# A change to a kernel

A Trainium2 kernel in raw Bass. Each change is traced through the code before it is run; then its result is given, and at the end why.

## The inputs

From the reference program:

~~~python
kernel_name = 'mk_macaron_d1_jaxref_r8_d0baf5'
~~~

The reference program's inputs, by name, type and shape:

~~~text
L0_attn_x: float32 [4, 1024, 128]
L0_attn_w_q12: float32 [128, 256]
L0_attn_w_k12: float32 [128, 256]
L0_attn_w_v: float32 [128, 128]
L0_attn_lambda_q1: float32 [128]
L0_attn_lambda_k1: float32 [128]
L0_attn_lambda_q2: float32 [128]
L0_attn_lambda_k2: float32 [128]
L0_ffn_Wr: float32 [8, 128]
L0_ffn_br: float32 [8]
L0_ffn_W1: float32 [8, 512, 128]
L0_ffn_b1: float32 [8, 512]
L0_ffn_W2: float32 [8, 128, 512]
L0_ffn_b2: float32 [8, 128]
L0_ffn_gamma: float32 [128]
L0_ffn_beta: float32 [128]
~~~

## The kernel

This version passes the check below. Parts that the changes do not touch are left out, as marked.

~~~python
import concourse.bass as bass
from concourse import mybir
from contextlib import ExitStack
F32 = mybir.dt.float32
F32R = mybir.dt.float32r
I32 = mybir.dt.int32
ALU = mybir.AluOpType
ACT = mybir.ActivationFunctionType
AX_X = mybir.AxisListType.X
PE, DVE, ACTE = mybir.EngineType.PE, mybir.EngineType.DVE, mybir.EngineType.Activation
P = 128
class Steps:
# ... lines 13 to 18 left out
def macaron_kernel(nc, x_in, w_q12, w_k12, w_v, lq1, lk1, lq2, lk2, Wr, br, W1, b1, W2, b2, gamma, beta, out):
    BATCHES, S, D = x_in.shape
    E, F, _ = W1.shape
    TB = S // P
# ... lines 23 to 25 left out
    PAIRS = 2 * TB
    GB = BATCHES // 2
    GN = GB * S
# ... lines 29 to 43 left out
    with ctx:
        def sb(name, cols, dt=F32, parts=P):
            return ctx.enter_context(nc.sbuf_tensor(name, [parts, cols], dt))
        def sem(name):
            return ctx.enter_context(nc.semaphore(name))
        banks = ctx.enter_context(nc.psum_tensor("banks", [P, 8 * 512], F32))
        def bank(i, a=0, b=512):
            return banks[:, i * 512 + a:i * 512 + b]
# ... lines 52 to 81 left out
        GT = GN // P
# ... lines 83 to 91 left out
        sum_r = sb("sum_r", TB * D)
        xnTh, xnTl = sb("xnTh", S, F32R), sb("xnTl", S, F32R)
        xh, xl = xnTh[:, 0:2 * P], xnTl[:, 0:2 * P]
        tgtT = sum_r
# ... lines 96 to 98 left out
        p1 = [scratch[:, i * S:(i + 1) * S] for i in range(3)]
        p2 = [scratch[:, (3 + i) * S:(4 + i) * S] for i in range(2)]
# ... lines 101 to 109 left out
        zb = sb("zb", PAIRS * D)
# ... lines 111 to 114 left out
        cmp1, after, found = zb[:, 0:E * GT], lent(PAIRS * E), lent(PAIRS)
# ... lines 116 to 120 left out
        zs = [zb, scratch[:, free:free + PAIRS * D], scratch[:, free + PAIRS * D:free + 2 * PAIRS * D], scratch[:, 0:PAIRS * D]]
        free += 2 * PAIRS * D
        sums = [sum_r] + [scratch[:, free + i * TB * D:free + (i + 1) * TB * D] for i in range(BATCHES - 1)]
        nb = sb("nb", 2 * TB)
        l1, l2 = sb("l1", TB), sb("l2", TB)
# ... lines 126 to 128 left out
        (router_loaded, router_ready, w_loaded, small_loaded, masks_made, pool_step, dve_step, wT_ps, w_half, w1_sb, w2_sb, wr_ps,
         lam_in, lam_ps, lam_exp, ln_stats, ln_rstd, rows_ready, rows_copied, tgtT_ps, tgtT_sb, logits_ps, lg_read,
         gap_ready, gap_exp, cnt_ready, prefix_ps, slots_ready, table_ready, pads_sent,
         xT_ps, xh_ready, xl_ready, h_ps, h_sb, hT_ps, hT_sb, y_ps, y_sb,
         z_used, xn_ready, xnT_ps, xnTh_sb, xnTl_sb, qkT_ps, qkT_sb, M_ps, M_sb, xm_ps, xmh_sb, xml_sb,
         s_ps, nb_ready, p_ready, diff_ready, dT_ps, dT_sb, oT_ps, oT_sb, o_ps, values_added, beta_added,
         ss_ready, so_ready, weighted, token_added, scaled, gained, merged, x_done, stored) = (sem(n) for n in (
            "router_loaded", "router_ready", "w_loaded", "small_loaded", "masks_made", "pool_step", "dve_step", "wT_ps", "w_half",
            "w1_sb", "w2_sb", "wr_ps", "lam_in", "lam_ps", "lam_exp", "ln_stats", "ln_rstd", "rows_ready",
            "rows_copied", "tgtT_ps", "tgtT_sb", "logits_ps", "lg_read", "gap_ready", "gap_exp", "cnt_ready",
            "prefix_ps", "slots_ready", "table_ready", "pads_sent", "xT_ps", "xh_ready",
            "xl_ready", "h_ps", "h_sb", "hT_ps", "hT_sb", "y_ps", "y_sb", "z_used", "xn_ready",
            "xnT_ps", "xnTh_sb", "xnTl_sb", "qkT_ps", "qkT_sb", "M_ps", "M_sb", "xm_ps", "xmh_sb", "xml_sb",
            "s_ps", "nb_ready", "p_ready", "diff_ready", "dT_ps", "dT_sb", "oT_ps", "oT_sb", "o_ps",
            "values_added", "beta_added", "ss_ready", "so_ready", "weighted", "token_added", "scaled", "gained", "merged", "x_done", "stored"))
# ... lines 144 to 182 left out
        def expert_offset(eng, table, step, s):
            _, values = nc.values_load_multi_w_load_instructions(
                table[0:1, s:s + 1], engines=[eng], min_val=0, max_val=(E - 1) * step,
                skip_runtime_bounds_check_because="VectorE clamps the table to the last expert")
            return values[0]
        def sent(T, r):
            return 16 * -(-(T - r) // RING)
        def y_gone(T):
            r = T % RING
            return (y_written[r], sent(T, r)) if T - RING < SLOTS else (y_sent[r], sent(T, r) - sent(SLOTS, r))
        N_SMALL = 10
        GROUPS = TB // QG
        Y_BEHIND = 12
        FIND_AT = (8, GSLOTS + 1)
        GATHER_AT = GSLOTS + 1
        MERGE_AT = GATHER_AT + 9
        MERGING = dict(zip(range(6), [1] * 6)) | {9: 2, 10: 2, 11: 2, 12: 1, 13: 2, 14: 2, 16: 1, 17: 1, 18: 1, 19: 1, 20: 2, 21: 2, 22: 1}
        STATS_AT, TURN_AT = 1, 9
# ... lines 201 to 206 stand in the diff
            eng.sem_inc(went_by, 1)
        block = ctx.enter_context(nc.Block())
        @block.sync
        def _(sp):
            for b in range(BATCHES):
                sp.dma_start(x[:, b * TB * D:(b + 1) * TB * D], x_v[b]).then_inc(x_loaded[b], 16)
            sp.dma_start(raw1.rearrange("f (g d) -> f g d", d=D), W1.rearrange("e (c f) d -> f (e c) d", f=P)).then_inc(w_loaded, 16)
            sp.dma_start(raw2.rearrange("d (e f) -> d e f", e=E), W2.rearrange("e d f -> d e f")).then_inc(w_loaded, 16)
            sp.dma_start(qkw[:, 0:2 * D], w_q12).then_inc(small_loaded, 16)
            sp.dma_start(qkw[:, 2 * D:4 * D], w_k12).then_inc(small_loaded, 16)
            sp.dma_start(wv[:, :], w_v).then_inc(small_loaded, 16)
            for i, l in enumerate((lq1, lk1, lq2, lk2)):
# ... lines 219 to 228 left out
            def group_ready(p, g):
                sp.wait_ge(table_ready, 2 * p + g + 1)
                sp.wait_ge(pads_sent, 16 * (2 + E * (2 * p + g + 1)))
                for par in range(2):
                    sp.wait_ge(rows_sent[par], 16 * PAIRS * (2 * p + g + 1))
# ... lines 234 to 268 left out
            sp.wait_ge(dT_ps, TB * BATCHES)
            for s in range(SLOTS):
# ... lines 271 to 277 left out
                if s == GSLOTS + 10:
                    all_sent(0)
                    for b in range(GB):
                        sp.dma_start(zs[b][:, :], results_v[b]).then_inc(zs_loaded[b], 16)
            all_sent(1)
            for b in range(GB, BATCHES):
# ... lines 284 to 289 left out
        def _(pool):
# ... lines 291 to 311 left out
            def rstd(n):
                wait_apart(pool, (ln_stats, n + 1))
                steps.then(pool.tensor_scalar(rs[n % LN], mv[n % LN][:, :, 1], EPS, 0.0, ALU.add, ALU.add))
                steps.then(pool.tensor_tensor(rs[n % LN], rs[n % LN], nhalf[:, :], ALU.pow))
                steps.then(pool.tensor_tensor(nm[n % LN], mv[n % LN][:, :, 0], rs[n % LN], ALU.mult))
                pool.tensor_scalar(nm[n % LN], nm[n % LN], -1.0, 0.0, ALU.mult, ALU.add).then_inc(ln_rstd, 1)
# ... lines 318 to 321 left out
            def scatter(p, b, pieces=range(2 * TB)):
                if pieces[0] == 0:
                    wait_apart(pool, (slots_ready, BATCHES * p + b + 1), (rows_copied, BATCHES * p + b + 1))
                for i in pieces:
                    j, k = i // 2, i % 2
                    pool.indirect_dma_start(rows[b // GB], bass.IndirectOffsetOnAxis(slot_v[:, b, j, k:k + 1], 0),
                                            rows_of(p, b)[:, j, k, :], None).then_inc(rows_sent[b % 2], 16)
            def gather(b, pieces):
                for i in pieces:
                    j, k = i // 2, i % 2
                    if i == 0:
                        wait_apart(pool, (found_rows, b + 1))
                    if i % TB == 0 and b:
                        wait_apart(pool, (z_used, 2 * b + i // TB - 1))
                    pool.indirect_dma_start(zb[:, i * D:(i + 1) * D], None, yrows[b // GB],
                                            bass.IndirectOffsetOnAxis(slot[:, b * PAIRS + i:b * PAIRS + i + 1], 0)).then_inc(z_loaded[i // TB], 16)
# ... lines 338 to 347 left out
            def value_scale(b, g):
                pool.wait_ge(ss_ready, GROUPS * b + g + 1)
                part = slice(g * QG, (g + 1) * QG)
                steps.then(pool.tensor_scalar(so[:, part], ss[:, part], OUT_GAIN / D, OUT_GAIN * EPS, ALU.mult, ALU.add))
                steps.then(pool.tensor_tensor(so[:, part], so[:, part], nhalf[:, 0:QG], ALU.pow))
                pool.tensor_tensor(so[:, part], so[:, part], r1[:, part], ALU.mult).then_inc(so_ready, 1)
            def merge_add(b):
                pool.wait_ge(scaled, b)
                rb = sum_r[:, :].rearrange("p (j d) -> p j d", j=TB)
# ... lines 357 to 359 left out
                pool.tensor_tensor(xb, xb, sum_r[:, :], ALU.add).then_inc(merged, 1)
# ... lines 361 to 363 left out
            def gain(b):
                pool.wait_ge(scaled, BATCHES + b)
                rb = sums[b][:, :].rearrange("p (j d) -> p j d", j=TB)
                pool.tensor_tensor(rb, rb, gammab[:, :].unsqueeze(1).broadcast_to([P, TB, D]), ALU.mult).then_inc(gained, 1)
            for b in range(BATCHES):
                rstd(b)
            for b in range(GB):
                scatter(0, b)
            for s in range(SLOTS):
                wait_apart(pool, (y_sb, s + 1))
                if s < 2 * PAIRS:
                    scatter(0, GB + s // PAIRS, range(s % PAIRS, s % PAIRS + 1))
                if 2 * PAIRS <= s < 2 * PAIRS + BATCHES:
                    add_beta(0, s - 2 * PAIRS)
                if s == GATHER_AT:
                    all_written(0)
                if GATHER_AT <= s < GATHER_AT + 2 * PAIRS:
                    i = s - GATHER_AT
                    gather(i // PAIRS, range(i % PAIRS, i % PAIRS + 1))
                if s in (MERGE_AT + 12, MERGE_AT + 22):
                    rstd(BATCHES + (s - MERGE_AT - 12) // 10)
# ... lines 385 to 416 stand in the diff
                    i = s - PLACED_AT
                    scatter(1, BATCHES - 1, range(i, i + 1))
                if s in (GSLOTS + 1, GSLOTS + 2, GSLOTS + 3, GSLOTS + 4):
                    add_beta(1, s - GSLOTS - 1)
                if s in (LAST_AT + 4, LAST_AT + 8):
                    add_tokens((s - LAST_AT) // 4 - 1)
                if s in (LAST_AT + 15, LAST_AT + 25):
                    rstd(4 * BATCHES + (s - LAST_AT - 15) // 10)
                if s in (LAST_AT + 19, LAST_AT + 29):
                    gain((s - LAST_AT - 19) // 10)
            for b in range(GB, BATCHES):
                add_tokens(b)
            rstd(4 * BATCHES + 2)
            rstd(4 * BATCHES + 3)
            gain(2)
        @block.scalar
        def _(act):
# ... lines 434 to 442 left out
            def normalise(dst, src, n, tiles=range(TB)):
                act.wait_ge(ln_rstd, n + 1)
                for j in tiles:
                    ins = act.activation(dst(j), src[:, j * D:(j + 1) * D], ACT.Identity, scale=rs[n % LN][:, j:j + 1], bias=nm[n % LN][:, j:j + 1])
                return ins
            def make_rows(p, b, n, tiles=range(TB)):
                if p:
                    act.wait_ge(rows_sent[b % 2], 16 * PAIRS * (BATCHES // 2 + b // 2))
                ins = normalise(lambda j: rows_of(p, b)[:, j, 0, 0:D], x[:, b * TB * D:(b + 1) * TB * D], n, tiles)
                if tiles[-1] == TB - 1:
                    ins.then_inc(rows_ready, 1)
            def make_xn(b, n, tiles=range(TB)):
                ins = normalise(lambda j: xn[b % 2][:, j * D:(j + 1) * D], x[:, b * TB * D:(b + 1) * TB * D], n, tiles)
                if tiles[-1] == TB - 1:
                    ins.then_inc(xn_ready, 1)
            def copy_rows(p, b):
                act.wait_ge(rows_ready, BATCHES * p + b + 1)
                rb = rows_of(p, b)[:, :, 0, 0:D]
                act.activation(rows_of(p, b)[:, :, 1, 0:D], rb, ACT.Copy)
                act.activation(tgt[:, b * TB * D:(b + 1) * TB * D].rearrange("p (j d) -> p j d", j=TB), rb, ACT.Copy).then_inc(rows_copied, 1)
            def copy_tgtT(a, i):
                act.wait_ge(tgtT_ps, 2 * a + i + 1)
                act.activation(tgtT[:, i * 512:(i + 1) * 512], bank(rows_bank(a)), ACT.Copy).then_inc(tgtT_sb, 1)
            def gap(a):
                act.wait_ge(gap_ready, a + 1)
                act.activation(ex[:, :], ex[:, :], ACT.Exp).then_inc(gap_exp, 1)
# ... lines 469 to 479 left out
            def relu_last(p, s):
# ... lines 481 to 486 left out
                act.activation(hT[:, k * F + c * P:k * F + (c + 1) * P], hT_at(k, c), ACT.Relu,
                               bias=biases[:, c:][:, bass.ds(at, 1)], scale=1.0).then_inc(h_rest, 1)
# ... lines 489 to 495 left out
            def copy_xnT(b):
                act.wait_ge(xnT_ps, b + 1)
                act.activation(xnTh[:, :], banks[:, 4 * 512:6 * 512], ACT.Copy).then_inc(xnTh_sb, 1)
            def copy_xm(b):
                for m in range(4):
                    act.wait_ge(xm_ps, 4 * b + m + 1)
                    act.activation(xmh[:, m * 512:(m + 1) * 512], bank(m), ACT.Copy).then_inc(xmh_sb, 1)
            def dT_copy(b, i):
                act.wait_ge(dT_ps, TB * b + i + 1)
                if b and i % QG == 0:
                    act.wait_ge(oT_ps, GROUPS * (b - 1) + i // QG + 1)
                act.activation(dT[i // QG].rearrange("p (k q) -> p k q", k=TB)[:, :, (i % QG) * P:(i % QG + 1) * P],
                               banks[:, 4 * 512:6 * 512].rearrange("p (k q) -> p k q", k=TB), ACT.Copy).then_inc(dT_sb, 1)
            def o_copy(b, g):
                act.wait_ge(oT_ps, GROUPS * b + g + 1)
                act.activation(oT[g], bank(6), ACT.Copy).then_inc(oT_sb, 1)
            def squares(b, g):
                act.wait_ge(o_ps, GROUPS * b + g + 1)
                for q in range(QG):
                    i = g * QG + q
                    ins = act.activation(oT[g][:, q * D:(q + 1) * D], bank(o_bank(b, g), q * P, (q + 1) * P), ACT.Square,
# ... lines 517 to 568 stand in the diff
                for j in tiles:
                    c = (f * TB + j) * 2
                    ins = act.activation(sums[f][:, j * D:(j + 1) * D], zs[f][:, 2 * j * D:(2 * j + 1) * D], ACT.Copy, scale=wts[:, c:c + 1])
                if tiles[-1] == TB - 1:
                    ins.then_inc(weighted, 1)
            def rescale(f, tiles):
                ins = normalise(lambda j: sums[f][:, j * D:(j + 1) * D], sums[f], 4 * BATCHES + f, tiles)
                if tiles[-1] == TB - 1:
                    ins.then_inc(scaled, 1)
            def turned_rows(p, b, n):
                make_rows(p, b, n)
                for i in range(2):
                    copy_tgtT(BATCHES * p + b, i)
                copy_rows(p, b)
# ... lines 583 to 585 left out
            for b in range(BATCHES):
                turned_rows(0, b, b)
                gap(b)
                if b == 0:
                    weights(range(E))
                if b == 1:
                    act.wait_ge(lam_ps, 1)
                    act.activation(lame[:, :], bank(5, 0, 2), ACT.Exp).then_inc(lam_exp, 1)
            n = BATCHES + 1
            act.wait_ge(table_ready, 2)
            for s in range(-2, SLOTS):
                step(0, s)
                if MERGE_AT + 25 <= s < MERGE_AT + 29:
                    j = 2 * (s - MERGE_AT - 25)
                    make_xn(0, n, range(j, j + 2))
            copy_xnT(0)
            copy_xm(0)
# ... lines 603 to 606 left out
            dT_copy(b, TB - 1)
            o_copy(b, 1)
            squares(b, 1)
            for s in range(-2, SLOTS):
                step(1, s)
                if s in (STATS_AT + 6, STATS_AT + 7):
                    j = 4 * (s - STATS_AT - 6)
                    make_rows(1, b, n, range(j, j + 4))
                if s in (TURN_AT, TURN_AT + 2):
                    copy_tgtT(a, (s - TURN_AT) // 2)
                if s == TURN_AT + 3:
                    copy_rows(1, b)
                if s == CHOOSE_AT + 3:
                    gap(a)
                if s == GSLOTS - 1:
                    act.wait_ge(table_ready, 4)
                for f in range(GB):
# ... lines 624 to 626 left out
                    scale = s - LAST_AT - 18 - 10 * f
                    if 0 <= scale < 2:
                        rescale(f, range(4 * scale, 4 * scale + 4))
            for f in range(GB, BATCHES):
# ... lines 631 to 633 left out
        def _(pe):
# ... lines 635 to 657 left out
            def turn_rows(a, i):
                pe.wait_ge(rows_ready, a + 1)
                if i:
                    pe.wait_ge(tgtT_sb, 2 * a + 1)
                elif a:
                    pe.wait_ge(tgtT_sb, 2 * a)
                    if rows_bank(a) == 7:
                        pe.wait_ge(slots_ready, a)
                for j in range(4):
                    ins = pe.transpose(bank(rows_bank(a), j * P, (j + 1) * P), rows_of(*divmod(a, BATCHES))[:, 4 * i + j, 0, 0:D], ident[:, :])
                ins.then_inc(tgtT_ps, 1)
            def logits(a):
                pe.wait_ge(tgtT_sb, 2 * a + 2)
                if a:
                    pe.wait_ge(slots_ready, a)
                lo = bank(7, 0, G).rearrange("p (e t) -> p e t", e=E)
                for j in range(TB):
                    ins = pe.matmul(lo[:, :, j], tgtT[:, j * P:(j + 1) * P], wrT[:, :], start=True, stop=True)
# ... lines 676 to 681 stand in the diff
                r = T % RING
                pe.wait_ge(xt_loaded[r], 16 * (T // RING + 1))
                if T:
                    pe.wait_ge(xl_ready, T)
                pe.transpose(bank(0, 0, P), xt_v[:, r, 0:D], ident[:, :]).then_inc(xT_ps, 1)
            def first(T, at):
                k = T % 2
                pe.wait_ge(xl_ready, T + 1)
                if T >= 2:
                    pe.wait_ge(h_sb, T - 1)
                three(bank(2 + k), xh[:, k * P:(k + 1) * P], xl[:, k * P:(k + 1) * P],
                      w1h[:, bass.ds(at, F)], w1l[:, bass.ds(at, F)]).then_inc(h_ps, 1)
            def turn_h(T):
# ... lines 695 to 727 left out
                if b:
                    pe.wait_ge(dT_sb, TB * b - 2)
                for t in range(TB):
                    ins = pe.transpose(bank(4 + t // 4, (t % 4) * P, (t % 4 + 1) * P), xn[b % 2][:, t * D:(t + 1) * D], ident[:, :])
                ins.then_inc(xnT_ps, 1)
            def multiply_M(b):
                pe.wait_ge(xnTh_sb, b + 1)
                pe.wait_ge(xnTl_sb, b + 1)
                for m in range(4):
                    if b:
                        pe.wait_ge(p_ready, 2 * TB * b - 1 + m // 2)
                    c, h = slice((m // 2) * D, (m // 2 + 1) * D), slice((m % 2) * 512, (m % 2 + 1) * 512)
# ... lines 740 to 745 stand in the diff
                        c, k = slice(m * S + i * P, m * S + (i + 1) * P), slice(h * 512, (h + 1) * 512)
                        ins = three(bank(2 * m + h), xmh[:, c], xml[:, c], xnTh[:, k], xnTl[:, k])
                    ins.then_inc(s_ps, 1)
            def turn(b, i):
                t = TB * b + i
# ... lines 751 to 756 stand in the diff
            def values(b, g, half):
                if half == 0:
                    pe.wait_ge(dT_sb, TB * b + (g + 1) * QG)
                    if GROUPS * b + g:
                        pe.wait_ge(values_added, GROUPS * b + g)
                for k in range(half * TB // 2, (half + 1) * TB // 2):
                    ins = pe.matmul(bank(6), xn[b % 2][:, k * D:(k + 1) * D], dT[g][:, k * QG * P:(k + 1) * QG * P],
                                    start=(k == 0), stop=(k == TB - 1))
                if half:
                    ins.then_inc(oT_ps, 1)
            def multiply_Wv(b, g):
                pe.wait_ge(oT_sb, GROUPS * b + g + 1)
                if o_bank(b, g) == 7:
                    pe.wait_ge(slots_ready, BATCHES + b)
                for q in range(QG):
                    ins = pe.matmul(bank(o_bank(b, g), q * P, (q + 1) * P), oT[g][:, q * P:(q + 1) * P], wv[:, :], start=True, stop=True)
                ins.then_inc(o_ps, 1)
# ... lines 774 to 808 stand in the diff
            for i in range(2):
                turn_rows(0, i)
            for b in range(BATCHES):
                logits(b)
                prefix(b)
                if b == 0:
                    weights(range(E))
                if b == 1:
                    pe.wait_ge(lam_in, 1)
                    pe.matmul(bank(5, 0, 2), ones[:, :], lamp[:, :], start=True, stop=True).then_inc(lam_ps, 1)
                    pe.wait_ge(small_loaded, 16 * N_SMALL)
                    for m in range(4):
                        ins = pe.transpose(bank(4, m * D, (m + 1) * D), qkw[:, m * D:(m + 1) * D], ident[:, :])
                    ins.then_inc(qkT_ps, 1)
                if b + 1 < BATCHES:
                    for i in range(2):
                        turn_rows(b + 1, i)
# ... lines 826 to 838 left out
            multiply_M(0)
# ... lines 840 to 842 left out
            turn(b, TB - 1)
            for half in range(2):
                values(b, 1, half)
# ... lines 846 to 848 left out
            for s in range(-2, SLOTS + 1):
                if s in (TURN_AT, TURN_AT + 2):
                    turn_rows(a, (s - TURN_AT) // 2)
# ... lines 852 to 854 left out
                if s == TURN_AT + 3:
                    logits(a)
                if s == CHOOSE_AT + 3:
                    prefix(a)
        @block.vector
        def _(dve):
# ... lines 861 to 882 left out
            def linked(ins):
                ins.then_inc(dve_step, 1)
                steps.n += 1
                wait_apart(dve, (dve_step, steps.n))
            def tile_stats(st, src, tiles=range(TB)):
                for j in tiles:
# ... lines 889 to 896 left out
            def sum_tile(j):
                return sum_r[:, j * D:(j + 1) * D]
            def x_stats(b, n):
                if n:
                    dve.wait_ge(ln_stats, n)
                linked(tile_stats(st_x, x_tile(b)))
                batch_stats(st_x, n)
            def read_logits(a):
                dve.wait_ge(logits_ps, a + 1)
                dve.tensor_tensor(by_expert(lg), bank(7, 0, G).rearrange("p (e t) -> p e t", e=E), over_tiles(brb), ALU.add).then_inc(lg_read, 1)
            def choose(a):
                dve.wait_ge(lg_read, a + 1)
                for m, oh in ((m1, oh1), (m2, oh2)):
                    steps.then(dve.tensor_reduce(m[:, :], by_tile(lg), AX_X, ALU.max))
                    steps.then(dve.tensor_tensor(by_tile(eq), by_tile(lg), over_experts(m), ALU.is_equal))
                    yield
                    steps.then(dve.tensor_tensor(eq[:, :], eq[:, :], first[:, :], ALU.mult))
                    steps.then(dve.tensor_reduce(kk[:, :], by_tile(eq), AX_X, ALU.max))
                    yield
                    steps.then(dve.tensor_tensor(by_tile(oh), by_tile(eq), over_experts(kk), ALU.is_equal))
                    if oh is oh1:
                        steps.then(dve.scalar_tensor_tensor(lg[:, :], oh1[:, :], -3.0e38, lg[:, :], ALU.mult, ALU.add))
                        yield
                dve.tensor_tensor(cnt[:, :], oh1[:, :], oh2[:, :], ALU.add).then_inc(cnt_ready, 1)
                dve.tensor_tensor(ex[:, :], m2[:, :], m1[:, :], ALU.subtract).then_inc(gap_ready, 1)
                yield
            def place(a, b):
                par, p = b % 2, a // BATCHES
                if p:
                    dve.wait_ge(rows_sent[par], 16 * PAIRS * (a // 2))
# ... lines 927 to 943 left out
                sf = slotf[:, b * PAIRS:(b + 1) * PAIRS]
                sv = sf.rearrange("p (t k) -> p t k", k=2)
                for k, oh in enumerate((oh1, oh2)):
# ... lines 947 to 949 left out
                dve.tensor_copy(slot[:, b * PAIRS:(b + 1) * PAIRS], sf).then_inc(slots_ready, 1)
                yield
            def at_once(pieces):
                for _ in pieces:
                    pass
            def route(p, b):
                read_logits(BATCHES * p + b)
                at_once(choose(BATCHES * p + b))
                at_once(place(BATCHES * p + b, b))
            def table(g):
# ... lines 960 to 987 left out
            def find(b):
                mine = slotf[:, b * PAIRS:(b + 1) * PAIRS]
                past = after.rearrange("p (i e) -> p i e", e=E)[:, :, 1:E]
                steps.then(dve.tensor_tensor(past, mine.unsqueeze(2).broadcast_to([P, PAIRS, E - 1]),
                                             base[:, 1:E].unsqueeze(1).broadcast_to([P, PAIRS, E - 1]), ALU.is_ge))
                yield
                g = b // GB
                steps.then(dve.tensor_tensor(past, past, shift[:, g * E:(g + 1) * E - 1].unsqueeze(1).broadcast_to([P, PAIRS, E - 1]), ALU.mult))
# ... lines 996 to 998 left out
                dve.wait_ge(rows_sent[b % 2], 16 * PAIRS * (b // GB + 1))
                dve.tensor_tensor(slot[:, b * PAIRS:(b + 1) * PAIRS], found[:, :], mine, ALU.add).then_inc(found_rows, 1)
# ... lines 1001 to 1034 left out
            def first_result(b, tiles, z, r):
                for j in tiles:
# ... lines 1037 to 1039 left out
            def second_result(b, tiles, z, r):
                for j in tiles:
# ... lines 1042 to 1044 left out
            def merge_tiles(b, tiles):
                h = tiles[0] * 2 // TB
                dve.wait_ge(z_loaded[h], 16 * TB * (b + 1))
                steps.then(first_result(b, tiles, zb, sum_r))
                second_result(b, tiles, zb, sum_r).then_inc(z_used, 1)
                dve.wait_ge(z_used, 2 * b + h + 1)
                return tile_stats(st_r, sum_tile, tiles)
            def center(n, r, tiles=range(TB)):
                dve.wait_ge(ln_stats, n + 1)
                for j in tiles:
# ... lines 1055 to 1057 left out
            def add_centered(b, n, r, tiles=range(TB)):
                dve.wait_ge(ln_rstd, n + 1)
                for j in tiles:
# ... lines 1061 to 1063 left out
            def first_merge(n):
                pairs = [range(j, j + 2) for j in range(0, TB, 2)]
                for h in range(2):
                    half = pairs[h * len(pairs) // 2:(h + 1) * len(pairs) // 2]
                    dve.wait_ge(z_loaded[h], 16 * TB)
                    for t in half:
                        steps.then(first_result(0, t, zb, sum_r))
                        yield
                    for t in half:
                        ins = second_result(0, t, zb, sum_r)
# ... lines 1074 to 1077 left out
                    for t in half:
                        ins = tile_stats(st_r, sum_tile, t)
                        if t is pairs[-1]:
                            linked(ins)
# ... lines 1082 to 1084 left out
                for t in pairs:
                    center(n, sum_r, t)
                    yield
                dve.wait_ge(beta_added, 1)
                for t in pairs:
                    steps.then(add_centered(0, n, sum_r, t))
                    yield
                for t in pairs:
                    ins = tile_stats(st_x, x_tile(0), t)
                    if t is pairs[-1]:
                        linked(ins)
# ... lines 1096 to 1098 left out
            def last_route(n):
                b, a = BATCHES - 1, 2 * BATCHES - 1
                add_values(b, 1)
                yield
                for t in (range(0, TB // 2), range(TB // 2, TB)):
                    ins = tile_stats(st_x, x_tile(b), t)
                    if t[-1] == TB - 1:
                        linked(ins)
# ... lines 1107 to 1109 left out
            def last_sums(b, n):
# ... lines 1111 to 1116 left out
                for t in pairs:
                    ins = tile_stats(st_r, lambda j: sums[b][:, j * D:(j + 1) * D], t)
                    if t is pairs[-1]:
                        linked(ins)
# ... lines 1121 to 1132 left out
            def xnT_rest(b):
                dve.wait_ge(xnTh_sb, b + 1)
                dve.tensor_tensor(xnTl[:, :], banks[:, 4 * 512:6 * 512], xnTh[:, :].bitcast(F32), ALU.subtract).then_inc(xnTl_sb, 1)
            def xm_rest(b):
                for m in range(4):
                    h = slice(m * 512, (m + 1) * 512)
                    dve.wait_ge(xmh_sb, 4 * b + m + 1)
                    dve.tensor_tensor(xml[:, h], bank(m), xmh[:, h].bitcast(F32), ALU.subtract).then_inc(xml_sb, 1)
            def add_values(b, g):
                dve.wait_ge(so_ready, GROUPS * b + g + 1)
                for q in range(QG):
                    i = g * QG + q
                    xi = x_tile(b)(i)
                    ins = dve.scalar_tensor_tensor(xi, bank(o_bank(b, g), q * P, (q + 1) * P), so[:, i:i + 1], xi, ALU.mult, ALU.add)
                ins.then_inc(values_added, 1)
                dve.wait_ge(values_added, GROUPS * b + g + 1)
            def attention(b, n):
                def maxima(i):
                    for m in range(2):
                        c = slice(2 * i + m, 2 * i + m + 1)
                        dve.wait_ge(s_ps, 2 * (TB * b + i) + m + 1)
                        dve.tensor_reduce(nb[:, c], banks[:, 2 * m * 512:(2 * m + 2) * 512], AX_X, ALU.max, negate=True).then_inc(nb_ready, 1)
                def difference(i):
                    c = slice(i, i + 1)
                    dve.wait_ge(p_ready, 2 * (TB * b + i) + 2)
                    if i % QG == QG - 1:
                        dve.reciprocal(r1[:, i - QG + 1:i + 1], l1[:, i - QG + 1:i + 1])
                    steps.then(dve.reciprocal(r2[:, c], l2[:, c]))
                    steps.then(dve.tensor_scalar(cc[:, c], l1[:, c], r2[:, c], nlam[:, 0:1], ALU.mult, ALU.mult))
                    pp = p1[(TB * b + i) % 3]
                    dve.scalar_tensor_tensor(pp, p2[i % 2], cc[:, c], pp, ALU.mult, ALU.add).then_inc(diff_ready, 1)
                last, after = b > 0, b < BATCHES - 1
# ... lines 1165 to 1200 stand in the diff
                x_stats(b, b)
            router_weights()
            for b in range(2, BATCHES):
                dve.wait_ge(x_loaded[b], 16)
                x_stats(b, b)
            for b in range(BATCHES):
                route(0, b)
                if b == 0:
                    small_weights()
                    weights(range(E))
                if b == 1:
                    at_once(table(0))
                    minus_lambda()
                    dve.wait_ge(qkT_ps, 1)
                    dve.tensor_copy(qkwT[:, :], bank(4)).then_inc(qkT_sb, 1)
            at_once(table(1))
# ... lines 1217 to 1222 left out
            for s in range(-2, SLOTS + 1):
                step(0, s)
                for g in range(GB):
                    if FIND_AT[g] <= s < FIND_AT[g] + 4 * GB:
                        next(finding[GB * g + (s - FIND_AT[g]) // 4])
                for _ in range(MERGING.get(s - MERGE_AT, 0)):
                    next(merging, None)
            at_once(merging)
            xnT_rest(0)
# ... lines 1232 to 1237 left out
            choosing, placing, tabling = choose(a), place(a, BATCHES - 1), table(1)
            ending = [last_sums(b, n + 1 + b) for b in range(BATCHES)]
            adding = [last_add(b) for b in range(BATCHES)]
            for s in range(-2, SLOTS + 1):
# ... lines 1242 to 1244 left out
                if s == TURN_AT + 3:
                    read_logits(a)
# ... lines 1247 to 1254 left out
                for f in range(GB):
# ... lines 1256 to 1259 left out
            for f in range(GB):
                at_once(adding[f])
            at_once(ending[2])
            at_once(ending[3])
            center(n + BATCHES, sums[BATCHES - 1])
            at_once(adding[2])
# ... lines 1266 to 1271 left out
def kernel(**inputs):
# ... lines 1273 to 1282 left out
    for i, (shape, dtype) in enumerate(_OUTS):
# ... lines 1284 to 1288 left out
~~~

## The check

Each version is built for the chip and then run in the instruction-level simulator with its race detector on. The run must end, and the outputs must be finite and agree with the reference within bounds. A version can fail by a data race, a semaphore race, a deadlock, NaN or inf, wrong values, a read of memory that it has not written, or a refusal by the build. The simulator fills memory that was never written with NaN and refuses most reads of bytes that still belong to an earlier tile.

## Change 1, to the kernel above

~~~diff
--- before.py
+++ after.py
@@ -201,6 +201,10 @@
         CHOOSE_AT = TURN_AT + 4
         PLACED_AT = CHOOSE_AT + 7
         LAST_AT = GSLOTS + 6
+        def halves_of(tiles):
+            return range(tiles * TB // 2, (tiles + 1) * TB // 2)
+        def choose_tile(b):
+            return 0 if b == BATCHES - 1 else 2
         def wait_apart(eng, *waits):
             for sem, v in waits:
                 eng.wait_ge(sem, v)
@@ -385,32 +389,35 @@
             all_written(1)
             n = BATCHES + 2
             for b in range(BATCHES):
-                if b > 1:
-                    scatter(1, b - 2, range(TB))
-                if b < BATCHES - 1:
+                last, after = b > 0, b < BATCHES - 1
+                if b == BATCHES - 1:
+                    scatter(1, b - 3, range(10, PAIRS))
+                if after:
                     rstd(n)
                     n += 1
+                if last:
+                    value_scale(b - 1, 1)
+                    rstd(n)
+                    n += 1
+                if after:
                     merge_add(b + 1)
-                if b:
-                    value_scale(b - 1, 1)
-                if b < 2:
-                    gather(b + 2, range(TB))
-                if b > 1:
-                    scatter(1, b - 2, range(TB, 2 * TB))
-                for _ in range((b > 0) + (b < BATCHES - 1)):
+                    if b < 2:
+                        gather(b + 2, range(4))
                     rstd(n)
                     n += 1
                 if b < 2:
-                    gather(b + 2, range(TB, 2 * TB))
+                    gather(b + 2, range(4, PAIRS))
+                if b == 2:
+                    scatter(1, b - 2, range(10))
+                if b == BATCHES - 1:
+                    scatter(1, b - 2)
                 value_scale(b, 0)
-            scatter(1, BATCHES - 2, range(6))
             value_scale(BATCHES - 1, 1)
             assert n == 4 * BATCHES - 1
             for s in range(SLOTS):
                 send(s)
-                if s % 2 and s < 20:
-                    i = 6 + s // 2
-                    scatter(1, BATCHES - 2, range(i, i + 1))
+                if s < PAIRS:
+                    scatter(1, BATCHES - 2, range(s, s + 1))
                 if s == STATS_AT + 3:
                     rstd(n)
                 if PLACED_AT <= s < PLACED_AT + 2 * TB:
@@ -517,52 +524,63 @@
                                          scale=r1[:, i:i + 1], accum_out=ss[:, i:i + 1])
                 ins.then_inc(ss_ready, 1)
             def attention(b, n):
-                def probabilities(i):
+                def probabilities(i, m):
                     t = TB * b + i
-                    for m, (pp, ll) in enumerate(((p1[t % 3], l1), (p2[t % 2], l2))):
-                        act.wait_ge(nb_ready, 2 * t + m + 1)
-                        if m == 0 and t >= 3:
-                            act.wait_ge(dT_ps, t - 2)
-                        if m == 1 and t >= 2:
-                            act.wait_ge(diff_ready, t - 1)
-                        act.activation(pp, banks[:, 2 * m * 512:(2 * m + 2) * 512], ACT.Exp,
-                                       bias=nb[:, 2 * i + m:2 * i + m + 1], scale=1.0,
-                                       accum_out=ll[:, i:i + 1]).then_inc(p_ready, 1)
+                    pp, ll = ((p1[t % 3], l1), (p2[t % 2], l2))[m]
+                    act.wait_ge(nb_ready, 2 * t + m + 1)
+                    if m == 0 and t >= 3:
+                        act.wait_ge(dT_ps, t - 2)
+                    if m == 1 and t >= 2:
+                        act.wait_ge(diff_ready, t - 1)
+                    act.activation(pp, banks[:, 2 * m * 512:(2 * m + 2) * 512], ACT.Exp,
+                                   bias=nb[:, 2 * i + m:2 * i + m + 1], scale=1.0,
+                                   accum_out=ll[:, i:i + 1]).then_inc(p_ready, 1)
                 last, after = b > 0, b < BATCHES - 1
                 a = BATCHES + b - 1
                 for i in range(TB):
                     if b == 0 and i == 0:
                         for r in range(RING):
                             act.wait_ge(y_written[r], sent(SLOTS, r))
-                    probabilities(i)
+                    if last and i == 2:
+                        o_copy(b - 1, 1)
+                    if i == TB - 1:
+                        if last:
+                            copy_tgtT(a, 0)
+                        o_copy(b, 0)
+                        dT_copy(b, i - 2)
+                        if after:
+                            make_xn(b + 1, n + after + last, halves_of(1))
+                    probabilities(i, 0)
+                    if after and i == TB - 1:
+                        copy_xnT(b + 1)
+                    probabilities(i, 1)
                     if last and i == 0:
                         dT_copy(b - 1, TB - 1)
                     if last and i == 2:
-                        o_copy(b - 1, 1)
-                    if after and i == 2:
-                        normalise(lambda j: sum_r[:, j * D:(j + 1) * D], sum_r, n).then_inc(scaled, 1)
-                    if last and i == 3:
                         squares(b - 1, 1)
-                    if i >= 2:
+                    if 2 <= i < TB - 1:
                         dT_copy(b, i - 2)
-                    if last and i == 5:
-                        make_rows(1, b - 1, n + after)
+                    if b > 1 and i == 1:
+                        copy_rows(1, b - 2)
+                    if b > 1 and i == choose_tile(b) + 1:
+                        gap(a - 1)
+                    if after and i in (2, 3):
+                        ins = normalise(lambda j: sum_r[:, j * D:(j + 1) * D], sum_r, n, halves_of(i - 2))
+                        if i == 3:
+                            ins.then_inc(scaled, 1)
+                    if last and i in (4, 5):
+                        make_rows(1, b - 1, n + after, halves_of(i - 4))
                     if after and i == 6:
-                        make_xn(b + 1, n + after + last)
-                    if last and i == 6:
-                        copy_tgtT(a, 0)
+                        make_xn(b + 1, n + after + last, halves_of(0))
+                if after:
+                    copy_xm(b + 1)
+                squares(b, 0)
                 if last:
                     copy_tgtT(a, 1)
-                o_copy(b, 0)
-                if after:
-                    copy_xnT(b + 1)
-                squares(b, 0)
                 dT_copy(b, TB - 2)
-                if after:
-                    copy_xm(b + 1)
-                if last:
+                if b == BATCHES - 1:
+                    copy_rows(1, b - 1)
                     gap(a)
-                    copy_rows(1, b - 1)
                 return n + 2 * after + last
             def weigh(f, tiles):
                 act.wait_ge(zs_loaded[f], 16)
@@ -676,6 +694,7 @@
                 ins.then_inc(logits_ps, 1)
             def prefix(a):
                 pe.wait_ge(cnt_ready, a + 1)
+                pe.wait_ge(lg_read, a + 1)
                 pe.matmul(bank(7, 0, G), upper[:, :], cnt[:, :], start=True, stop=True)
                 pe.matmul(bank(7, G, 2 * G), ones[:, :], cnt[:, :], start=True, stop=True).then_inc(prefix_ps, 1)
             def turn_x(T):
@@ -740,6 +759,8 @@
                     three(bank(m), Mh[:, c], Ml[:, c], xnTh[:, h], xnTl[:, h]).then_inc(xm_ps, 1)
             def scores(b, i):
                 for m in range(2):
+                    pe.wait_ge(xmh_sb, 4 * b + 2 * m + 2 * i // TB + 1)
+                    pe.wait_ge(xml_sb, 4 * b + 2 * m + 2 * i // TB + 1)
                     if i:
                         pe.wait_ge(p_ready, 2 * (TB * b + i) + m - 1)
                     for h in range(2):
@@ -751,6 +772,9 @@
                 pe.wait_ge(diff_ready, t + 1)
                 if t:
                     pe.wait_ge(dT_sb, t)
+                if i == TB - 2 and b < BATCHES - 1:
+                    pe.wait_ge(xnTh_sb, b + 2)
+                    pe.wait_ge(xnTl_sb, b + 2)
                 for k in range(TB):
                     ins = pe.transpose(bank(4 + k // 4, (k % 4) * P, (k % 4 + 1) * P), p1[t % 3][:, k * P:(k + 1) * P], ident[:, :])
                 ins.then_inc(dT_ps, 1)
@@ -774,35 +798,38 @@
             def attention(b):
                 last, after = b > 0, b < BATCHES - 1
                 a = BATCHES + b - 1
-                pe.wait_ge(xmh_sb, 4 * b + 4)
-                pe.wait_ge(xml_sb, 4 * b + 4)
                 for i in range(TB):
+                    if i == TB - 1:
+                        turn(b, i - 2)
                     scores(b, i)
+                    if b > 1 and i == 0:
+                        logits(a - 1)
                     if last and i == 0:
                         turn(b - 1, TB - 1)
-                    if last and i in (1, 2):
-                        values(b - 1, 1, i - 1)
-                    if last and i == 3:
+                    if last and i == 1:
+                        values(b - 1, 1, 0)
+                        values(b - 1, 1, 1)
+                    if last and i == 2:
                         multiply_Wv(b - 1, 1)
-                    if i >= 2:
+                    if b > 1 and i == choose_tile(b) + 1:
+                        prefix(a - 1)
+                    if 2 <= i < TB - 1:
                         turn(b, i - 2)
-                    if last and i in (6, 7):
-                        turn_rows(a, i - 6)
-                    if i in (6, 7):
-                        values(b, 0, i - 6)
-                if last:
-                    logits(a)
+                    if i == 6:
+                        values(b, 0, 0)
+                        values(b, 0, 1)
+                    if last and i == 6:
+                        turn_rows(a, 0)
                 if after:
                     turn_xn(b + 1)
+                if last:
+                    turn_rows(a, 1)
                 multiply_Wv(b, 0)
                 if after:
-                    pe.wait_ge(xnTh_sb, b + 2)
-                    pe.wait_ge(xnTl_sb, b + 2)
+                    multiply_M(b + 1)
                 turn(b, TB - 2)
-                if after:
-                    multiply_M(b + 1)
-                if last:
-                    pe.wait_ge(lg_read, a + 1)
+                if b == BATCHES - 1:
+                    logits(a)
                     prefix(a)
             router_weights()
             pe.wait_ge(router_ready, 1)
@@ -1165,36 +1192,42 @@
                 a = BATCHES + b - 1
                 for i in range(TB):
                     maxima(i)
+                    if after and i == TB - 1:
+                        xnT_rest(b + 1)
                     if i:
                         difference(i - 1)
+                    if b > 1 and i == 0:
+                        read_logits(a - 1)
+                    if last and i == 0:
+                        add_values(b - 1, 0)
                     if after and i == 0:
-                        merge_tiles(b + 1, range(TB // 2))
+                        merge_tiles(b + 1, halves_of(0))
                     if after and i == 1:
-                        linked(merge_tiles(b + 1, range(TB // 2, TB)))
+                        linked(merge_tiles(b + 1, halves_of(1)))
                         batch_stats(st_r, n)
                         n += 1
-                    if last and i == 4:
+                    if b > 1 and i == choose_tile(b):
+                        at_once(choose(a - 1))
+                    if last and i == 3:
                         add_values(b - 1, 1)
                         x_stats(b - 1, n)
                         n += 1
+                    if b > 1 and i == choose_tile(b) + 2:
+                        at_once(place(a - 1, b - 2))
+                    if b == BATCHES - 1 and i == 4:
+                        at_once(table(0))
                     if after and i == 5:
                         dve.wait_ge(merged, b + 1)
                         x_stats(b + 1, n)
                         n += 1
-                difference(TB - 1)
-                if last:
-                    read_logits(a)
-                if after:
-                    xnT_rest(b + 1)
-                if last:
-                    at_once(choose(a))
                 if after:
                     xm_rest(b + 1)
-                add_values(b, 0)
-                if last:
+                difference(TB - 1)
+                if b == BATCHES - 1:
+                    read_logits(a)
+                    at_once(choose(a))
+                    add_values(b, 0)
                     at_once(place(a, b - 1))
-                if b == GB:
-                    at_once(table(0))
                 return n
             for b in range(2):
                 dve.wait_ge(x_loaded[b], 16)
~~~

### Trace

1. The diff, hunk by hunk.
 - Helpers: adds `halves_of` and `choose_tile` (0 for batch 3, else 2).
 - Pool: reorders `rstd`, `value_scale`, `merge_add`, `gather` and `scatter`, touching zb, rows, `z_loaded` and `rows_sent`.
 - ACT `attention`: splits `probabilities` by m; moves `o_copy`, `make_xn`, `copy_xnT`, `copy_xm`, `copy_tgtT`, `copy_rows` and `gap`.
 - PE `prefix`: gains `pe.wait_ge(lg_read, a + 1)` (bank 7).
 - PE `scores`: gains per-block waits on `xmh_sb` and `xml_sb` (banks 0-3).
 - PE `turn`: gains waits on `xnTh_sb` and `xnTl_sb` at tile 6.
 - PE `attention`: drops the two waits for `4 * b + 4`, reorders the calls, defers `logits`/`prefix` of a-1 into the next batch.
 - DVE `attention`: `xnT_rest` moves into tile 7, `add_values(b-1, 0)` to tile 0 of the next batch; `choose`, `place` and `table(0)` move.

2. `halves_of`, with TB = 8 from `range(tiles * TB // 2, (tiles + 1) * TB // 2)`: argument 0 gives 0..3, argument 1 gives 4..7. Python's left-to-right precedence does what is meant.

3. Does the n of Pool's `rstd` match DVE's statistics? DVE b=0: merge statistics 6, `x_stats(1)` 7. b=1: 8, then `x_stats(0)` 9 at tile 3, then `x_stats(2)` 10 at tile 5. Pool b=1: `rstd(8)`, `value_scale(0, 1)`, `rstd(9)`, `merge_add(2)`, four gathers, `rstd(10)`. ACT uses n, n+after, n+after+last, the same three numbers. b=3 has one number on each side. The counts agree.

4. Gathers. `gather(2, range(4))` in b=0 waits z_used 2·2+0-1 = 3, supplied by `merge_tiles(1, half 0)` at tile 0. Piece 8 waits 4, supplied at tile 1. `merge_tiles(2, ...)` in b=1 needs `z_loaded` 16·8·3, issued by Pool in b=0. No cycle.

5. sum_r is also `tgtT`. Does `merge_tiles(3, half 0)` in b=2 overwrite `tgtT` while the deferred `logits(4)` reads it? DVE runs `read_logits(a - 1)` first at tile 0, and that waits `logits_ps`, which comes from the last logits matmul. Closed. In the other direction, `copy_tgtT(a, 0)` at tile 7 follows ACT's `make_xn`, whose `ln_rstd` follows DVE's `merged` wait. Closed too.

6. Tile 7 on ACT, PE and DVE. PE: `turn(b, 5)` needs diff_ready 8b+6, from `difference(5)` at tile 6. ACT's `dT_copy(b, 5)` makes dT_sb 8b+6, the value `turn_xn(b+1)` waits for (`TB * b - 2` with b+1). `copy_xnT` overwrites xnTh after `xnT_ps`, raised by PE transposes issued after `scores(b, 7)`. The Trainium skill's TensorE page says matmuls start and complete in program order, so those reads are finished. `turn(b, 6)` waits for both xnT copies before writing banks 4 and 5. `probabilities(7, 1)` needs diff_ready 8b+6, already given. No cycle.

7. `multiply_M(b+1)` writes bank m. For m=0,1 it waits p_ready 16(b+1)-1, the end of `probabilities(7, 0)`; for m=2,3 it waits the end of `(7, 1)`. Banks 0-3 are free of scores by then, since `nb_ready` precedes each exponential.

8. Who reads banks 0-3 after that? ACT `copy_xm`: `act.activation(xmh[:, m * 512:(m + 1) * 512], bank(m), ...)` with `xmh_sb` +1 per m. DVE `xm_rest`: `dve.tensor_tensor(xml[:, h], bank(m), ...)` with `xml_sb` +1 per m. So block m's bank is free only when both counts reach 4b+m+1.

9. `scores(b, 0)`, m=0: the waits are `4 * b + 2 * m + 2 * i // TB + 1` = 4b+1 on both semaphores. As an operand wait this is right: c = 0..127 lies in xmh block 0. But the loop `for h in range(2)` writes `bank(2 * m + h)`, banks 0 and 1. Bank 1 holds xm block 1, whose readers finish at 4b+2. For i=0 the `if i:` wait is absent. m=1 waits 4b+3 and writes banks 2 and 3; bank 3's readers finish at 4b+4.

10. Does anything else order PE's write of bank 1 behind those reads? The removed lines in PE `attention` were `pe.wait_ge(xmh_sb, 4 * b + 4)` and `pe.wait_ge(xml_sb, 4 * b + 4)`. Between `multiply_M(b+1)` and `scores(b+1, 0)` PE runs `turn(b, 6)`, which waits diff_ready 8b+7, dT_sb 8b+6 and the xnT copies; `difference(6)` precedes `xm_rest` on DVE, so diff_ready says nothing about block 1. In b=1 and b=2 `multiply_Wv` comes before `multiply_M`. For b=0, lines 840-842 are left out, but the old wait stood inside `attention` itself, and the call sequence shown there is `multiply_M(0)` followed by the attention loop.

11. Is the overlap real in time? With xmh_sb = 1 and xml_sb = 1, PE runs three matmuls into bank 0, then writes bank 1, while DVE's subtraction of block 1 (512 fp32 columns from PSUM, 1x mode) has only just followed block 0's. At the least nothing orders the two. The PSUM page makes TensorE-write against a reader on one bank × quadrant a collision, and a lost xm block would spoil xml.

12. Remaining places. `prefix` with the lg_read wait guards bank 7. `place(4)` at DVE tile 4 of b=2 is later than PE's `multiply_Wv(1, 1)` at tile 2, which waits slots_ready 5 if `o_bank(1, 1)` is 7; that would be a cycle, since tile 4's maxima need PE scores. `o_bank` is left out, so this stays undecided, and it lies two batches after step 9. In b=3 `place(5)` at tile 2 meets the wait for 6. Scatter of (1,0) completes in Pool b=3 before `make_rows(1, 2)` needs it; zb as `cmp1` at b=3 tile 4 is past the last merge.

13. Ranking: the bank 1 and bank 3 overwrites in `scores(b, 0)` are met first, at the first attention batch, on printed lines. The possible cycle over `slots_ready` comes later and depends on an unseen line. The forecast is a data race: PE's score matmuls against ACT's and DVE's reads of xm in bank 1.

Verdict before the run: it fails with a data race (chance of passing: 6 in 100).

### Result

The version failed with a data race.

~~~text
PsumBankConflict: PSUM bank conflict (core 0): PE WRITE(banks) and the earlier Activation READ(banks) both use PSUM bank 1, partitions 0-31, and nothing orders them: the earlier instruction is Activation instruction #318 and engine PE is only synchronized with Activation instructions through #317.
Prior Instruction I-6464 : ACT Activation wait:S[xm_ps]>=2 out=[dt.float32r@xmh_set+512:[[2048, 128], [1, 512]]] in=[dt.float32@banks_set+512:[[4096, 128], [1, 512]], 0, 1, 0] func=ActivationFunctionType.Copy  update:S[xmh_sb]++1
Current Instruction I-12641 :  PE Matmult out=[dt.float32@banks_set+512:[[4096, 128], [1, 512]]] in=[dt.float32r@xnTh_set+512:[[1024, 128], [1, 512]], dt.float32r@xmh_set:[[2048, 128], [1, 128]]] start_tensor_calc=True stop_tensor_calc=False tile_size=(128, 128) tile_position=(0, 0) 
~~~

## Trying a fix

Step 9 found it, with step 10 excluding another order: Activation #318, waiting `xm_ps`>=2, is batch 0's block 1 `copy_xm`; PE's I-12641 writes bank 1 ordered only through #317. Both scores waits must cover both blocks, for bank 3 and DVE's readers too.

~~~diff
--- before.py
+++ after.py
@@ -760,6 +760,6 @@
             def scores(b, i):
                 for m in range(2):
-                    pe.wait_ge(xmh_sb, 4 * b + 2 * m + 2 * i // TB + 1)
-                    pe.wait_ge(xml_sb, 4 * b + 2 * m + 2 * i // TB + 1)
+                    pe.wait_ge(xmh_sb, 4 * b + 2 * m + 2)
+                    pe.wait_ge(xml_sb, 4 * b + 2 * m + 2)
                     if i:
                         pe.wait_ge(p_ready, 2 * (TB * b + i) + m - 1)
~~~

At 4b+2 and 4b+4, both readers of each written bank pair have finished, and every tile's operands are covered. `copy_xm` and `xm_rest` need only `multiply_M`, which PE issues before these scores, so no cycle arises. The per-half waiting stays. The remaining risk is a hidden fault in the reordered bank 7 work: `o_bank` is left out, though the old order makes bank 7 impossible for group 0 of batches 1 and 2. Chance of passing: 84 in 100.

The patched version passed the check.

The pass confirms that 4b+2 and 4b+4 close the conflict, though the patched version was not run on a chip. The patch cures the fault and orders slightly more than it must: bank 0's first write now waits for block 1's readers too. "need only `multiply_M`" is false: `xm_rest` also waits for `copy_xm`, by `dve.wait_ge(xmh_sb, 4 * b + m + 1)`; still no cycle. The change's other hunks ran together, so none is proven alone.

## Why change 1 failed

The deciding rule comes from the code: before a bank is overwritten, both of its readers must have finished. The deleted `pe.wait_ge(xmh_sb, 4 * b + 4)` and its `xml_sb` twin protected all four banks before the change. A chip can be harmed too, if the accesses overlap in time (not run): the PSUM page of the Trainium skill says that such a collision mostly corrupts the read. A read that came after PE's write would take scores in place of xm.

The trace in hindsight. Steps 8 to 10 decided it and hold: each bank's two readers, the wait set against the second bank of the loop, and no other wait between.

Step 12 rested on the left-out `o_bank`: PE's `multiply_Wv(1, 1)` might wait for `slots_ready` 5 ahead of `place(4)`. The patched version keeps those lines and ends, so that cycle does not exist there. Step 10 calls the attention loop after `multiply_M(0)` shown, but for batch 0 that loop stands in left-out lines; the message confirms that nothing there ordered the pair. Step 11's count of matmuls in `three` is also unprinted, and its overlap in time was not measured.

To carry over. When one wait for all PSUM blocks is split into waits per block, check each bank that is written against all of its earlier readers, besides checking that the operand columns are ready. A bound derived from the operand's block need not cover a loop that writes a second bank.
